# Compressed interaction network over embeddings with a three-layer dense top

A Trainium2 kernel in raw Bass, and a series of changes to it. Each change is traced through the code, then its result is given.

The kernel gathers 39 embedding tables for 512 rows, forms field products in 16 steps of 512 columns, and feeds the pooled results to a dense top. Each step is a list of units: VectorE multiplies replicated operands, PE accumulates the products into `acc0` or `acc1`, and ScalarE evacuates these accumulators with the bias. Some units are split: ScalarE rounds `z_full` into `z_head`, VectorE forms `z_tail`, and PE issues three matmuls per tile; the other units go through `z_whole`. Every engine but GpSimd takes its ring slots or counts from `Step.place`, and hand-written semaphores order all buffers. SyncE stores x1 to DRAM and reloads it replicated, while GpSimd performs the gathers.

## The inputs

The reference program's inputs, by name, type and shape:

~~~text
dense_ctx: float32 [512, 16]
ids: int32 [512, 39]
tbl_0: float32 [12500, 16]
tbl_1: float32 [1250, 16]
tbl_2: float32 [1250, 16]
tbl_3: float32 [1250, 16]
tbl_4: float32 [1250, 16]
tbl_5: float32 [1250, 16]
tbl_6: float32 [125000, 16]
tbl_7: float32 [1000, 16]
tbl_8: float32 [1250, 16]
tbl_9: float32 [12500, 16]
tbl_10: float32 [1250, 16]
tbl_11: float32 [125000, 16]
tbl_12: float32 [1000, 16]
tbl_13: float32 [125000, 16]
tbl_14: float32 [1000, 16]
tbl_15: float32 [12500, 16]
tbl_16: float32 [12500, 16]
tbl_17: float32 [125000, 16]
tbl_18: float32 [1000, 16]
tbl_19: float32 [125000, 16]
tbl_20: float32 [1250, 16]
tbl_21: float32 [1250, 16]
tbl_22: float32 [1000, 16]
tbl_23: float32 [1000, 16]
tbl_24: float32 [125000, 16]
tbl_25: float32 [12500, 16]
tbl_26: float32 [125000, 16]
tbl_27: float32 [12500, 16]
tbl_28: float32 [1250, 16]
tbl_29: float32 [125000, 16]
tbl_30: float32 [1250, 16]
tbl_31: float32 [12500, 16]
tbl_32: float32 [125000, 16]
tbl_33: float32 [1250, 16]
tbl_34: float32 [125000, 16]
tbl_35: float32 [125000, 16]
tbl_36: float32 [1250, 16]
tbl_37: float32 [1000, 16]
tbl_38: float32 [125000, 16]
W_top1: float32 [400, 512]
b_top1: float32 [512]
W_top2: float32 [512, 256]
b_top2: float32 [256]
W_top3: float32 [256, 1]
L0_rec_W0: float32 [128, 1521]
L0_rec_b0: float32 [128]
L0_rec_W1: float32 [128, 4992]
L0_rec_b1: float32 [128]
L0_rec_W2: float32 [128, 4992]
L0_rec_b2: float32 [128]
~~~

## The kernel

This version passes the check below.

~~~python
from contextlib import ExitStack
import concourse.bass as bass
from concourse import mybir
F32 = mybir.dt.float32
F32R = mybir.dt.float32r
I32 = mybir.dt.int32
U32 = mybir.dt.uint32
ALU = mybir.AluOpType
ACT = mybir.ActivationFunctionType
AX = mybir.AxisListType
P = 128
B, NF, D, H = 512, 39, 16, 128
CH = B // P
SPC = 4
STEPS = CH * SPC
N = B * D // STEPS
BS = N // D
JL, KL = 8, 16
NJ = 5
ND = (NF + 1) // 2
DPT = P // NF
NT0 = -(-ND // DPT)
NK1 = H // KL
ROWS_X0 = NF + ND - 1
JLAST = NF - (NJ - 1) * JL
GB = P // D
GRP = N // P
NG = NF + 1
L0_UNITS = [(t, min(2, NT0 - t)) for t in range(0, NT0, 2)]
def l0_rows(t):
    return NF * min(DPT, ND - DPT * t)
A_UNITS = [(J, K) for K in (0, 2) for J in range(NJ)]
B_UNITS = [(J, K) for K in (4, 6) for J in range(NJ)]
UNITS = ([("A", u) for u in A_UNITS] + [("B", u) for u in B_UNITS])
L0_FIRST = 7
for n_, u_ in enumerate(L0_UNITS):
    UNITS.insert(L0_FIRST + 2 * n_, ("L0", u_))
NU = len(UNITS)
L0_ALL = [i for i, (kind, _) in enumerate(UNITS) if kind == "L0"]
L0_LAST = L0_ALL[-1]
A_LAST = max(i for i, (kind, _) in enumerate(UNITS) if kind == "A")
B_FIRST = min(i for i, (kind, _) in enumerate(UNITS) if kind == "B")
SPLIT_MORE = [i for i in range(0, NU, 2) if i not in L0_ALL] + [21]
SPLIT_LESS = [i for i in SPLIT_MORE if i not in (16, 21)]
def is_split(i, q):
    return i in (SPLIT_MORE if q % SPC < 2 else SPLIT_LESS)
def units_before(q, split):
    return sum(is_split(i, step) == split for step in range(q) for i in range(NU))
SPLIT_PER_CHUNK = units_before(SPC, True)
WHOLE_PER_CHUNK = units_before(SPC, False)
RING_W = 4
RING_F = 2
RING_S = 3
assert SPLIT_PER_CHUNK % RING_S == 0 and SPLIT_PER_CHUNK % RING_F == 0 and WHOLE_PER_CHUNK % RING_W == 0
class Step:
    def __init__(self, c, q, has_next=True):
        self.c, self.q, self.has_next = c, q, has_next
        self.static = isinstance(c, int)
    def count(self, per_step, const):
        return self.c * (SPC * per_step) + (per_step * self.q + const)
    def units(self):
        if self.q == -1:
            return L0_ALL
        rest = [i for i in range(NU) if i not in L0_ALL]
        if not self.has_next:
            return rest
        if self.static and self.c * SPC + self.q == 0:
            return L0_ALL + rest
        return list(range(NU))
    def place(self, i, split, through=0):
        order = self.units()
        upto = order if i is None else order[:order.index(i) + through]
        before = sum(is_split(u, self.q) == split for u in upto)
        if self.q == -1:
            return before, before
        per = SPLIT_PER_CHUNK if split else WHOLE_PER_CHUNK
        const = before + units_before(self.q, split) + sum(is_split(u, -1) == split for u in L0_ALL)
        return self.c * per + const, const
    def done(self, i, split):
        return self.place(i, split, 1)[0]
def wait(eng, sem, value):
    if isinstance(value, int) and value <= 0:
        return
    eng.wait_ge(sem, value)
def build(nc, dense_ctx, ids, tables, w_top1, b_top1, w_top2, b_top2, w_top3, w0, b0, w1, b1, w2, b2,
          ident_in, mask_in, out):
    ctx = ExitStack()
    with ctx:
        def sb(name, shape, dt=F32):
            return ctx.enter_context(nc.sbuf_tensor(name, shape, dt))
        def ps(name):
            return ctx.enter_context(nc.psum_tensor(name, [P, 512], F32))
        def sem(name):
            return ctx.enter_context(nc.semaphore(name))
        x0_dram = nc.dram_tensor("x0_scratch", [ROWS_X0, B * D], F32).ap()
        x1_dram = nc.dram_tensor("x1_scratch", [STEPS, H, N], F32).ap()
        l1_split, l1_whole = ([(u[0], u[1] + m) for i, (kind, u) in enumerate(UNITS) if kind != "L0"
                               and split in (is_split(i, 0), is_split(i, 2)) for m in range(2)]
                              for split in (True, False))
        l1_split.sort(key=lambda t: t[0] == NJ - 1)
        l1_whole.sort(key=lambda t: t[0] == NJ - 1)
        w1_head = sb("w1_head", [P, len(l1_split), H], F32R)
        w1_tail = sb("w1_tail", [P, len(l1_split), H], F32R)
        w1_whole = sb("w1_whole", [P, len(l1_whole), H])
        w0_tiles = sb("w0_tiles", [P, NT0, H])
        w2_tiles = sb("w2_tiles", [P, NF, H])
        ident = sb("ident", [P, P])
        mask = sb("mask", [P, GB])
        bias = sb("bias", [P, 3])
        bias16 = sb("bias16", [P, 1])
        bias_top = sb("bias_top", [P, 6])
        wt3 = sb("wt3", [P, 2])
        g_sum = sb("g_sum", [P, NG, P])
        raw = g_sum[:, 0:NF, :].rearrange("p a b -> p (a b)")
        rep_j = sb("rep_j", [P, 2, NJ, N])
        rep_l0 = sb("rep_l0", [P, 1 + NT0, N])
        rep_x1 = sb("rep_x1", [P, NK1, N])
        z_whole = sb("z_whole", [P, RING_W, 2, N])
        z_bytes = z_whole[:].rearrange("p r t n -> p (r t n)")
        w0_raw = z_bytes[:, 0:NF * NF]
        w0_sym = z_bytes[:, 2048:2048 + ND * NF].rearrange("p (d j) -> p d j", d=ND)
        z_full = sb("z_full", [P, RING_F, 2, N])
        z_head = sb("z_head", [P, RING_S, 2, N], F32R)
        z_tail = sb("z_tail", [P, RING_S, 2, N], F32R)
        idx = sb("idx", [P, NF], I32)
        emb = sb("emb", [P, NF, D])
        x0_sb = sb("x0_sb", [P, P * D])
        x0_p = sb("x0_p", [P, CH * GRP, NF])
        x0_blk = sb("x0_blk", [P, GRP, NG, GB])
        x1_sb = sb("x1_sb", [P, N])
        x2_sb = sb("x2_sb", [P, N])
        x2_p = sb("x2_p", [P, GRP, H])
        z0 = sb("z0", [P, B])
        z1 = sb("z1", [P, B])
        wt1 = rep_j[:, 0, 0:4, :]
        wt2 = rep_l0[:].rearrange("p a n -> p (a n)")[:, 0:4 * 256].rearrange("p (t m) -> p t m", t=4)
        dense = rep_l0[:, 2, 0:CH * 16].rearrange("p (c f) -> p c f", c=CH)
        dense_t = rep_l0[0:16, 3]
        h1 = rep_x1[:, 0:4, :]
        h2 = rep_x1[:, 4:6, :]
        z2 = rep_x1[:, 6, :]
        y_sb = x1_sb[0:1, :]
        acc1 = [ps("acc1_even"), ps("acc1_odd")]
        acc0 = ps("acc0")
        turn_x2_ps = ps("turn_x2")
        turn_x0 = ps("turn_x0")
        g_ps = [ps("g_even"), ps("g_odd")]
        z2_ps = ps("z2_ps")
        h1_ps = [acc1[0], acc0, turn_x0, acc1[1]]
        ld_const, ld_w0, ld_w1, ld_w2, ld_top = sem("ld_const"), sem("ld_w0"), sem("ld_w1"), sem("ld_w2"), sem("ld_top")
        ld_dense = sem("ld_dense")
        ld_idx, ld_idx_first, gathered = sem("ld_idx"), sem("ld_idx_first"), sem("gathered")
        x0_stored, x1_stored = sem("x0_stored"), sem("x1_stored")
        first_stored, ld_first, ld_second = sem("first_stored"), sem("ld_first"), sem("ld_second")
        ld_rep_j = [sem("ld_rep_j_even"), sem("ld_rep_j_odd")]
        ld_rep_l0, ld_x1_a, ld_x1_b = sem("ld_rep_l0"), sem("ld_x1_a"), sem("ld_x1_b")
        out_stored = sem("out_stored")
        sp_passed, pe_passed, pool_passed = sem("sp_passed"), sem("pe_passed"), sem("pool_passed")
        w0_staged, w_turned, w_copied, w_tailed = (sem("w0_staged"), sem("w_turned"),
                                                              sem("w_copied"), sem("w_tailed"))
        b2_scaled = sem("b2_scaled")
        whole_ready, whole_used = sem("whole_ready"), sem("whole_used")
        full_ready, head_ready, tail_ready, split_used = (sem("full_ready"), sem("head_ready"), sem("tail_ready"),
                                                          sem("split_used"))
        x1_made, x2_made, z0_made = sem("x1_made"), sem("x2_made"), sem("z0_made")
        emb_turned, x0_made, x0_zeroed, x0_turned, x0p_made = (sem("emb_turned"), sem("x0_made"), sem("x0_zeroed"),
                                                               sem("x0_turned"), sem("x0p_made"))
        blk_ones, blk_made, x2_turned, x2p_made = sem("blk_ones"), sem("blk_made"), sem("x2_turned"), sem("x2p_made")
        g_summed, g_made, z1_made, z2_summed, z2_made = (sem("g_summed"), sem("g_made"), sem("z1_made"),
                                                         sem("z2_summed"), sem("z2_made"))
        dense_turned, dense_made = sem("dense_turned"), sem("dense_made")
        h1_summed, h1_made, h2_summed, h2_made, y_summed, y_made = (
            sem("h1_summed"), sem("h1_made"), sem("h2_summed"), sem("h2_made"), sem("y_summed"), sem("y_made"))
        w1_view = raw.rearrange("h (j k) -> h j k", j=NF).rearrange("h j (l g) -> h j l g", g=NK1)
        turns = []
        def w1_source(J, K):
            return w1_view[:, J * JL:min(J * JL + JL, NF), :, K]
        for a, b_ in ((0, 4), (4, NT0 - 1), (NT0 - 1, NT0)):
            srcs = [w0_sym[:, DPT * t:min(DPT * t + DPT, ND), :].rearrange("p d j -> p (d j)") for t in range(a, b_)]
            turns.append((srcs, l0_rows(a), "w0", a))
        for kind, tiles in (("split", l1_split), ("whole", l1_whole)):
            a = 0
            while a < len(tiles):
                rows = JLAST * KL if tiles[a][0] == NJ - 1 else P
                b_ = a
                while b_ < len(tiles) and b_ - a < 4 and (tiles[b_][0] == NJ - 1) == (rows < P):
                    b_ += 1
                turns.append(([w1_source(*t) for t in tiles[a:b_]], rows, kind, a))
                a = b_
        last_w1_turn = len(turns)
        for a in range(0, NF, 4):
            js = list(range(a, min(a + 4, NF)))
            turns.append(([raw[:, j * H:(j + 1) * H] for j in js], P, "w2", a))
        turn_bank = [turn_x2_ps, g_ps[0], g_ps[1], z2_ps]
        first_bank = [turn_x2_ps, g_ps[0], g_ps[1], turn_x0]
        splits_upto = [sum(t[2] == "split" for t in turns[:g + 1]) for g in range(len(turns))]
        def turn_dst(kind, rows, a, n):
            dst = {"w0": w0_tiles, "split": w1_head, "whole": w1_whole, "w2": w2_tiles}[kind]
            return dst[0:rows, a:a + n, :]
        PE_TURN_X2, PE_G = 5, (9, 12, 14, 16)
        PE_EMB = (3, 8, 13, 18)
        PE_X0P = {3: (7, 12, 17), 4: (7,)}
        PE_DENSE = 10
        PE_Z2 = 18
        Z2_PER_UNIT = 4
        PE_Z2_END = PE_Z2 + -(-NF // Z2_PER_UNIT) - NU
        TAIL_LAG = 2
        DVE_LAG = 7
        LAG = 3
        def x0_parts(bank, part):
            dst = x0_sb[0:NF, :].rearrange("j (b d) -> j b d", d=D)[:, :, 4 * part:4 * part + 4]
            return dst.rearrange("j b m -> j m b"), bank[0:NF, :].rearrange("j (m b) -> j m b", m=4)
        def x0p_part(q, n):
            return PE_X0P[q].index(n) + (0 if q == 3 else len(PE_X0P[3]))
        def used(eng, st, i):
            split = is_split(i, st.q)
            wait(eng, split_used if split else whole_used, st.done(i, split))
        def k_rows(J):
            return JLAST * KL if J == NJ - 1 else P
        block = ctx.enter_context(nc.Block())
        @block.sync
        def _(sp):
            def settle():
                sp.sem_inc(sp_passed, 1)
            sp.dma_start(idx[:], ids[0:P, :]).then_inc(ld_idx_first, 16)
            sp.dma_start(ident[:], ident_in).then_inc(ld_const, 16)
            sp.dma_start(mask[:], mask_in).then_inc(ld_const, 16)
            for i, b_ in enumerate((b0, b1, b2)):
                sp.dma_start(bias[:, i:i + 1], b_.rearrange("(p o) -> p o", o=1)).then_inc(ld_const, 16)
            sp.dma_start(w0_raw, w0).then_inc(ld_w0, 16)
            sp.dma_start(raw, w1).then_inc(ld_w1, 16)
            def store_x0(c, cols, semaphore):
                dst = bass.ds(c * (P * D) + cols.start, cols.stop - cols.start)
                sp.dma_start(x0_dram[0:NF, dst], x0_sb[0:NF, cols]).then_inc(semaphore, 16)
                sp.dma_start(x0_dram[NF:ROWS_X0, dst], x0_sb[0:ROWS_X0 - NF, cols]).then_inc(semaphore, 16)
            def load_rep_j(st):
                settle()
                cols = bass.ds(st.count(N, 0), N)
                for J in range(NJ):
                    src = x0_dram[J * JL:(J + 1) * JL, cols].unsqueeze(1).to_broadcast([JL, KL, N])
                    sp.dma_start(rep_j[:, st.q % 2, J], src).then_inc(ld_rep_j[st.q % 2], 16)
            def load_rep_l0(st, tiles, semaphore):
                settle()
                for t in tiles:
                    first = DPT * max(t - 1, 0)
                    n = min(DPT, ND - first)
                    rows = x0_dram[first:first + NF, bass.ds(st.count(N, 0), N)]
                    src = bass.AP(tensor=rows.tensor, offset=rows.offset, dep_tracking_offset=rows.dep_tracking_offset,
                                  ap=[[B * D if t > 0 else 0, n], [B * D, NF], [1, N]])
                    sp.dma_start(rep_l0[0:n * NF, t], src).then_inc(semaphore, 16)
            def mults_done(st, i):
                settle()
                wait(sp, whole_ready, st.done(i, False))
                settle()
                wait(sp, full_ready, st.done(i, True))
                settle()
            def load_x1(st, half, semaphore):
                settle()
                src = x1_dram[bass.ds(st.count(1, 0), 1)].rearrange("s (l g) n -> (s l) g n", g=NK1)
                src = src[:, half * 4:half * 4 + 4, :].rearrange("l g n -> l (g n)").unsqueeze(0).to_broadcast([JL, KL, 4 * N])
                sp.dma_start(rep_x1[:, half * 4:half * 4 + 4, :], src).then_inc(semaphore, 16)
            def store_x1(st):
                wait(sp, x1_made, st.count(1, 1))
                settle()
                dst = x1_dram[bass.ds(st.count(1, 0), 1)].rearrange("s k n -> (s k) n")
                sp.dma_start(dst, x1_sb[:]).then_inc(x1_stored, 16)
                wait(sp, x1_stored, st.count(16, 16))
                settle()
            for t in range(2):
                sp.dma_start(wt3[:, t:t + 1], w_top3[t * P:(t + 1) * P]).then_inc(ld_dense, 16)
            for t in range(6):
                b_ = b_top1[t * P:(t + 1) * P] if t < 4 else b_top2[(t - 4) * P:(t - 3) * P]
                sp.dma_start(bias_top[:, t:t + 1], b_.rearrange("(p o) -> p o", o=1)).then_inc(ld_dense, 16)
            sp.wait_ge(w_turned, last_w1_turn)
            sp.dma_start(raw, w2).then_inc(ld_w2, 16)
            sp.wait_ge(x0_made, 4)
            store_x0(0, slice(0, N), first_stored)
            sp.wait_ge(first_stored, 32)
            load_rep_l0(Step(0, 0), range(3), ld_first)
            load_rep_l0(Step(0, 0), range(3, 5), ld_second)
            load_rep_l0(Step(0, 0), range(5, 1 + NT0), ld_rep_l0)
            store_x0(0, slice(N, P * D), x0_stored)
            load_rep_j(Step(0, 0))
            sp.wait_ge(x0_stored, 32)
            mults_done(Step(0, -1), None)
            load_rep_l0(Step(0, 1), range(1 + NT0), ld_rep_l0)
            store_x1(Step(0, 0))
            load_x1(Step(0, 0), 0, ld_x1_a)
            load_x1(Step(0, 0), 1, ld_x1_b)
            load_rep_j(Step(0, 1))
            store_x1(Step(0, 1))
            mults_done(Step(0, 0), A_LAST)
            load_x1(Step(0, 1), 0, ld_x1_a)
            def step(c, q, has_next=True, chunk_after=False):
                st, prev, nxt = Step(c, q, has_next), Step(c, q - 1), Step(c, q + 1)
                mults_done(prev, None)
                if not has_next:
                    load_x1(st, 1, ld_x1_b)
                    sp.dma_start(wt1[:, 0:3, :], w_top1[0:3 * P].rearrange("(t p) m -> p t m", p=P)).then_inc(ld_top, 16)
                    sp.dma_start(wt1[0:16, 3, :], w_top1[3 * P:3 * P + 16]).then_inc(ld_top, 16)
                    sp.dma_start(wt2, w_top2.rearrange("(t p) m -> p t m", p=P)).then_inc(ld_top, 16)
                    sp.dma_start(dense, dense_ctx.rearrange("(c p) f -> p c f", p=P)).then_inc(ld_top, 16)
                    return
                if q == 3 and chunk_after:
                    wait(sp, x0_stored, c * 32 + 64)
                load_rep_l0(nxt, range(1 + NT0), ld_rep_l0)
                load_x1(st, 1, ld_x1_b)
                load_rep_j(nxt)
                store_x1(nxt)
                mults_done(st, A_LAST)
                load_x1(nxt, 0, ld_x1_a)
                if q == 2 and chunk_after:
                    wait(sp, x0_made, c * 4 + 8)
                    settle()
                    store_x0(c + 1, slice(0, P * D), x0_stored)
            step(0, 1)
            with sp.Fori(0, CH - 1) as c:
                for q in range(2, 6):
                    step(c, q, chunk_after=True)
            for q in range(2, 4):
                step(CH - 1, q, has_next=q < 3)
            sp.wait_ge(y_made, 1)
            sp.dma_start(out.rearrange("b o -> o b"), y_sb).then_inc(out_stored, 16)
            sp.wait_ge(out_stored, 16)
        @block.gpsimd
        def _(pool):
            def gather(c):
                if isinstance(c, int) and c == 0:
                    pool.wait_ge(ld_idx_first, 16)
                else:
                    pool.wait_ge(gathered, c * (16 * NF))
                    pool.dma_start(idx[:], ids[bass.ds(c * P, P), :]).then_inc(ld_idx, 16)
                    pool.wait_ge(ld_idx, c * 16)
                    pool.wait_ge(emb_turned, c * 4)
                pool.sem_inc(pool_passed, 1)
                for f in range(NF):
                    pool.indirect_dma_start(
                        out=emb[:, f, :], out_offset=None, in_=tables[f],
                        in_offset=bass.IndirectOffsetOnAxis(ap=idx[:, f:f + 1].bitcast(U32), axis=0)
                    ).then_inc(gathered, 16)
            gather(0)
            with pool.Fori(1, CH) as c:
                gather(c)
        @block.tensor
        def _(pe):
            turned = [0]
            def turn_weights(g):
                srcs, rows, kind, _ = turns[g]
                if g >= len(turn_bank):
                    old = g - len(turn_bank)
                    pe.wait_ge(w_copied, old + 1)
                    wait(pe, w_tailed, splits_upto[old])
                for m, src in enumerate(srcs):
                    mm = pe.transpose(turn_bank[g % len(turn_bank)][0:rows, m * P:(m + 1) * P], src, ident[:])
                mm.then_inc(w_turned, 1)
            def turn_first(part):
                for m in range(4):
                    mm = pe.transpose(first_bank[part][0:NF, m * P:(m + 1) * P], emb[:, :, 4 * part + m], ident[:])
                mm.then_inc(emb_turned, 1)
            def turn_emb(c, part):
                if part == 0:
                    pe.wait_ge(gathered, c * (16 * NF) + 16 * NF)
                    wait(pe, x0p_made, c * 4)
                wait(pe, x0_made, c * 4 + part)
                pe.sem_inc(pe_passed, 1)
                for m in range(4):
                    mm = pe.transpose(turn_x0[0:NF, m * P:(m + 1) * P], emb[:, :, 4 * part + m], ident[:])
                mm.then_inc(emb_turned, 1)
            def turn_x0p(c, part):
                if part == 0:
                    pe.wait_ge(x0_made, c * 4 + 4)
                wait(pe, x0p_made, c * 4 + part)
                for m in range(GRP):
                    g = part * GRP + m
                    mm = pe.transpose(turn_x0[:, m * P:(m + 1) * P], x0_sb[:, g * P:(g + 1) * P], ident[:])
                mm.then_inc(x0_turned, 1)
            def unit(st, i):
                kind, u = UNITS[i]
                split = is_split(i, st.q)
                count, at = st.place(i, split)
                slot = at % (RING_S if split else RING_W)
                wait(pe, tail_ready if split else whole_ready, count + 1)
                if kind == "L0":
                    tiles = [(w0_tiles[0:l0_rows(t), t], l0_rows(t), t == 0, t == NT0 - 1)
                             for t in range(u[0], u[0] + u[1])]
                    acc = acc0
                    if i == L0_FIRST:
                        wait(pe, x1_made, st.count(1, 1))
                else:
                    J, K = u
                    tiles = []
                    for m in range(2):
                        r, first = k_rows(J), i == 0 and m == 0
                        last = i == NU - 1 and m == 1
                        if split:
                            n = l1_split.index((J, K + m))
                            tiles.append(((w1_head[0:r, n], w1_tail[0:r, n]), r, first, last))
                        else:
                            tiles.append((w1_whole[0:r, l1_whole.index((J, K + m))], r, first, last))
                    acc = acc1[st.q % 2]
                    if i == 0:
                        wait(pe, x2_made, st.count(1, -1))
                for m, (w, r, first, last) in enumerate(tiles):
                    if split:
                        head, tail = z_head[0:r, slot, m], z_tail[0:r, slot, m]
                        pe.matmul(acc[:], w[0], head, start=first, stop=False)
                        pe.matmul(acc[:], w[0], tail, start=False, stop=False)
                        mm = pe.matmul(acc[:], w[1], head, start=False, stop=last)
                    else:
                        mm = pe.matmul(acc[:], w, z_whole[0:r, slot, m], start=first, stop=last)
                mm.then_inc(split_used if split else whole_used, 1)
            def turn_x2(st):
                wait(pe, x2_made, st.count(1, 1))
                wait(pe, x2p_made, st.count(1, 0))
                for g in range(GRP):
                    mm = pe.transpose(turn_x2_ps[:, g * P:(g + 1) * P], x2_sb[:, g * P:(g + 1) * P], ident[:])
                mm.then_inc(x2_turned, 1)
            def g_products(st, groups):
                if groups[0] == 0:
                    wait(pe, x2p_made, st.count(1, 1))
                    wait(pe, blk_made, st.count(1, 1))
                for g in groups:
                    if g >= 2:
                        pe.wait_ge(g_made, st.count(GRP, g - 1))
                    pe.matmul(g_ps[g % 2][:, 0:NG * GB], x2_p[:, g], x0_blk[:, g].rearrange("p j b -> p (j b)"),
                              start=True, stop=True).then_inc(g_summed, 1)
            def l2_products(c, js):
                if js[0] == 0:
                    wait(pe, g_made, c * (GRP * SPC) + GRP * SPC)
                for j in js:
                    mm = pe.matmul(z2_ps[:, bass.ds(c * P, P)], w2_tiles[:, j], g_sum[:, j, :], start=j == 0, stop=j == NF - 1)
                if js[-1] == NF - 1:
                    mm.then_inc(z2_summed, 1)
            def step(c, q, has_next=True, chunk_next=None):
                st, prev = Step(c, q, has_next), Step(c, q - 1)
                for n, i in enumerate(st.units()):
                    if not has_next and n == PE_DENSE:
                        pe.wait_ge(ld_top, 16 * 4)
                        for m in range(CH):
                            mm = pe.transpose(turn_x0[0:16, m * P:(m + 1) * P], dense[:, m], ident[:])
                        mm.then_inc(dense_turned, 1)
                    if not (st.static and c * SPC + q == 0):
                        if n == PE_TURN_X2:
                            turn_x2(prev)
                        if n in PE_G:
                            g_products(prev, (PE_G.index(n),))
                    if q == 2 and chunk_next is not None and n in PE_EMB:
                        turn_emb(chunk_next, PE_EMB.index(n))
                    if chunk_next is not None and n in PE_X0P.get(q, ()):
                        turn_x0p(chunk_next, x0p_part(q, n))
                    if q in (4, 5):
                        first = (n - PE_Z2 + (q - 4) * NU) * Z2_PER_UNIT
                        if 0 <= first < NF:
                            l2_products(c, range(first, min(first + Z2_PER_UNIT, NF)))
                    unit(st, i)
            pe.wait_ge(ld_const, 16 * 5)
            pe.wait_ge(w0_staged, 2 * ND - 1)
            for g in range(last_w1_turn):
                if turns[g][2] != "w0":
                    pe.wait_ge(ld_w1, 16)
                turn_weights(g)
            pe.wait_ge(ld_w2, 16)
            for g in range(last_w1_turn, len(turns)):
                turn_weights(g)
            pe.wait_ge(ld_dense, 16 * 8)
            pe.wait_ge(w_copied, len(turns))
            wait(pe, w_tailed, splits_upto[-1])
            pe.wait_ge(gathered, 16 * NF)
            for part in range(4):
                turn_first(part)
            first = Step(0, -1)
            for i in first.units():
                unit(first, i)
            for part in range(SPC):
                turn_x0p(0, part)
            step(0, 0)
            step(0, 1)
            with pe.Fori(0, CH - 1) as c:
                for q in range(2, 6):
                    step(c, q, chunk_next=c + 1)
            for q in range(2, 4):
                step(CH - 1, q, has_next=q < 3)
            last = Step(CH - 1, 3, False)
            def top1(m, t, **flags):
                rhs = (z0[:], z1[:], z2, dense_t)[t]
                w = wt1[0:16, 3, m * P:(m + 1) * P] if t == 3 else wt1[:, t, m * P:(m + 1) * P]
                return pe.matmul(h1_ps[m][:], w, rhs, **{"start": False, "stop": False, **flags})
            pe.wait_ge(z0_made, STEPS)
            pe.wait_ge(dense_made, 1)
            top1(0, 3, start=True)
            top1(0, 0)
            turn_x2(last)
            top1(1, 3, start=True)
            top1(1, 0)
            g_products(last, (0, 1))
            top1(2, 3, start=True)
            top1(2, 0)
            g_products(last, (2, 3))
            top1(3, 3, start=True)
            top1(3, 0)
            pe.wait_ge(z1_made, CH)
            for m in range(4):
                top1(m, 1)
            l2_products(CH - 1, range(NF))
            pe.wait_ge(z2_made, 1)
            for m in range(4):
                top1(m, 2, stop=True).then_inc(h1_summed, 1)
            for t in range(4):
                pe.wait_ge(h1_made, t + 1)
                for m in range(2):
                    mm = pe.matmul(g_ps[m][:], wt2[:, t, m * P:(m + 1) * P], h1[:, t], start=t == 0, stop=t == 3)
                    if t == 3:
                        mm.then_inc(h2_summed, 1)
            for t in range(2):
                pe.wait_ge(h2_made, t + 1)
                mm = pe.matmul(turn_x2_ps[0:1, :], wt3[:, t:t + 1], h2[:, t], start=t == 0, stop=t == 1)
            mm.then_inc(y_summed, 1)
        @block.vector
        def _(dve):
            nc.vector.memset(x0_sb[:], 0.0).then_inc(x0_zeroed, 1)
            dve.wait_ge(ld_w0, 16)
            def diagonal(start, n):
                return w0_raw[:, start:start + (NF + 1) * (n - 1) + 1:NF + 1]
            nc.vector.tensor_copy(w0_sym[:, 0, :], diagonal(0, NF)).then_inc(w0_staged, 1)
            for d in range(1, ND):
                nc.vector.tensor_tensor(w0_sym[:, d, 0:NF - d], diagonal(d, NF - d), diagonal(NF * d, NF - d),
                                        ALU.add).then_inc(w0_staged, 1)
                nc.vector.tensor_tensor(w0_sym[:, d, NF - d:NF], diagonal(NF * (NF - d), d), diagonal(NF - d, d),
                                        ALU.add).then_inc(w0_staged, 1)
            dve.wait_ge(ld_const, 16 * 5)
            nc.vector.tensor_scalar(bias16[:], bias[:, 2:3], float(D), None, ALU.mult).then_inc(b2_scaled, 1)
            for g in range(GRP):
                nc.vector.tensor_copy(x0_blk[:, g, NF, :], mask[:]).then_inc(blk_ones, 1)
            n = 0
            for g, (srcs, rows, kind, a) in enumerate(turns):
                if kind == "split":
                    dve.wait_ge(w_copied, g + 1)
                    m = len(srcs)
                    nc.vector.tensor_tensor(
                        w1_tail[0:rows, a:a + m], turn_bank[g % len(turn_bank)][0:rows, 0:m * P].rearrange(
                            "p (t h) -> p t h", t=m),
                        w1_head[0:rows, a:a + m].bitcast(F32), ALU.subtract).then_inc(w_tailed, 1)
            def operands(st, i):
                kind, u = UNITS[i]
                if kind == "L0":
                    t, n = u
                    r = l0_rows(t)
                    return rep_l0[0:r, 0:1].to_broadcast([r, n, N]), rep_l0[0:r, 1 + t:1 + t + n]
                J, K = u
                return rep_j[:, st.q % 2, J:J + 1].to_broadcast([P, 2, N]), rep_x1[:, K:K + 2]
            def tail(st, i):
                count, at = st.place(i, True)
                slot = at % RING_S
                dve.wait_ge(head_ready, count + 1)
                wait(dve, split_used, count + (1 - RING_S))
                nc.vector.tensor_tensor(z_tail[:, slot], z_full[:, at % RING_F],
                                        z_head[:, slot].bitcast(F32), ALU.subtract).then_inc(tail_ready, 1)
            def product(st, i):
                split = is_split(i, st.q)
                count, at = st.place(i, split)
                slot = at % (RING_F if split else RING_W)
                if st.q == -1 and i == L0_FIRST:
                    dve.wait_ge(ld_first, 16 * 3)
                elif st.q == -1 and UNITS[i][1] == L0_UNITS[1]:
                    dve.wait_ge(ld_second, 16 * 2)
                elif st.q == -1 and UNITS[i][1] == L0_UNITS[2]:
                    dve.wait_ge(ld_rep_l0, 16 * (NT0 - 4))
                elif i == L0_FIRST:
                    dve.wait_ge(ld_rep_l0, st.count(16 * (1 + NT0), 32 * (1 + NT0) - 16 * 5))
                if i == 0:
                    dve.wait_ge(ld_rep_j[st.q % 2], st.c * (16 * NJ * SPC // 2) + 16 * NJ * (st.q // 2 + 1))
                    dve.wait_ge(ld_x1_a, st.count(16, 16))
                if i == B_FIRST:
                    dve.wait_ge(ld_x1_b, st.count(16, 16))
                in0, in1 = operands(st, i)
                rows, tiles = in0.shape[0], in0.shape[1]
                if split:
                    wait(dve, tail_ready, count + (1 - RING_F))
                    nc.vector.tensor_tensor(z_full[:, slot], in0, in1, ALU.mult).then_inc(full_ready, 1)
                else:
                    wait(dve, whole_used, count + (1 - RING_W))
                    nc.vector.tensor_tensor(z_whole[0:rows, slot, 0:tiles], in0, in1, ALU.mult).then_inc(whole_ready, 1)
            def sum_x1(st):
                dve.wait_ge(x1_made, st.count(1, 1))
                nc.vector.tensor_reduce(z0[:, bass.ds(st.count(BS, 0), BS)], x1_sb[:].rearrange("p (b d) -> p b d", d=D),
                                        AX.X, ALU.add).then_inc(z0_made, 1)
            def step(c, q, has_next=True):
                st = Step(c, q, has_next)
                late = []
                order = st.units()
                for n, i in enumerate(order):
                    if is_split(i, q) and len(late) == RING_F:
                        tail(st, late.pop(0))
                    product(st, i)
                    if late and (order.index(late[0]) <= n - TAIL_LAG):
                        tail(st, late.pop(0))
                    if is_split(i, q):
                        late.append(i)
                    if st.static and c * SPC + q == 0 and n == order.index(L0_LAST):
                        sum_x1(st)
                    if has_next and q >= 0 and n == order.index(L0_LAST) + DVE_LAG:
                        sum_x1(Step(c, q + 1))
                for i in late:
                    tail(st, i)
            for part in (1, 3):
                dve.wait_ge(emb_turned, part + 1)
                dst, src = x0_parts(first_bank[part], part)
                nc.vector.tensor_copy(dst, src).then_inc(x0_made, 1)
            dve.wait_ge(w_turned, sum(t[2] == "w0" for t in turns))
            step(0, -1)
            step(0, 0)
            step(0, 1)
            with dve.Fori(0, CH - 1) as c:
                for q in range(2, 6):
                    step(c, q)
            for q in range(2, 4):
                step(CH - 1, q, has_next=q < 3)
        @block.scalar
        def _(act):
            act.wait_ge(ld_const, 16 * 5)
            def copy_turned(g):
                srcs, rows, kind, a = turns[g]
                act.wait_ge(w_turned, g + 1)
                m = len(srcs)
                nc.scalar.activation(turn_dst(kind, rows, a, m),
                                     turn_bank[g % len(turn_bank)][0:rows, 0:m * P].rearrange("p (t h) -> p t h", t=m),
                                     ACT.Copy).then_inc(w_copied, 1)
            def copy_emb(c, part):
                if part == 0:
                    wait(act, x0_stored, c * 32)
                    wait(act, x0_turned, c * SPC)
                act.wait_ge(emb_turned, c * 4 + (part + 1))
                dst, src = x0_parts(turn_x0, part)
                nc.scalar.activation(dst, src, ACT.Copy).then_inc(x0_made, 1)
            def copy_x0p(c, part):
                act.wait_ge(x0_turned, c * SPC + (part + 1))
                nc.scalar.activation(x0_p[:, part * GRP:(part + 1) * GRP, :],
                                     turn_x0[:].rearrange("p (g j) -> p g j", g=GRP)[:, :, 0:NF],
                                     ACT.Copy).then_inc(x0p_made, 1)
            def make_x1(st):
                used(act, Step(st.c, st.q - 1), L0_LAST)
                wait(act, x1_stored, st.count(16, 0))
                wait(act, z0_made, st.count(1, 0))
                nc.scalar.activation(x1_sb[:], acc0[:], ACT.Identity, bias=bias[:, 0:1]).then_inc(x1_made, 1)
            def make_x2(st):
                used(act, st, NU - 1)
                wait(act, x2_turned, st.count(1, 0))
                nc.scalar.activation(x2_sb[:], acc1[st.q % 2][:], ACT.Identity, bias=bias[:, 1:2]).then_inc(x2_made, 1)
            def make_blk(st):
                wait(act, g_summed, st.count(GRP, 0))
                part = st.q % SPC
                act.wait_ge(x0p_made, st.count(1, SPC - part))
                for b_ in range(GB):
                    ins = nc.scalar.activation(x0_blk[:, :, 0:NF, b_], x0_p[:, part * GRP:(part + 1) * GRP, :], ACT.Copy,
                                               scale=mask[:, b_:b_ + 1])
                ins.then_inc(blk_made, 1)
            def make_x2p(st):
                act.wait_ge(x2_turned, st.count(1, 1))
                wait(act, g_summed, st.count(GRP, 0))
                nc.scalar.activation(x2_p[:], turn_x2_ps[:].rearrange("p (g h) -> p g h", g=GRP),
                                     ACT.Copy).then_inc(x2p_made, 1)
            def copy_g(st, groups):
                if st.q % SPC == 0 and groups[0] == 0:
                    assert PE_Z2_END <= PE_G[0]
                    wait(act, z2_summed, st.c + st.q // SPC)
                for g in groups:
                    act.wait_ge(g_summed, st.count(GRP, g + 1))
                    b_ = (st.q % SPC) * BS + g * GB
                    nc.scalar.activation(g_sum[:, :, b_:b_ + GB],
                                         g_ps[g % 2][:, 0:NG * GB].rearrange("p (j b) -> p j b", b=GB),
                                         ACT.Copy).then_inc(g_made, 1)
            def make_z1(c):
                act.wait_ge(g_made, c * (SPC * GRP) + SPC * GRP)
                nc.scalar.activation(z1[:, bass.ds(c * P, P)], g_sum[:, NF, :], ACT.Copy).then_inc(z1_made, 1)
            def head(st, i):
                count, at = st.place(i, True)
                slot = at % RING_S
                act.wait_ge(full_ready, count + 1)
                wait(act, split_used, count + (1 - RING_S))
                nc.scalar.activation(z_head[:, slot], z_full[:, at % RING_F], ACT.Copy).then_inc(head_ready, 1)
            def step(c, q, has_next=True, chunk_next=None):
                st, prev = Step(c, q, has_next), Step(c, q - 1)
                first = st.static and c * SPC + q == 0
                order = st.units()
                for n, i in enumerate(order):
                    if is_split(i, q):
                        head(st, i)
                    if not first:
                        if n == 2:
                            make_x2(prev)
                        if n == 3:
                            make_blk(prev)
                        if n == PE_TURN_X2 + LAG:
                            make_x2p(prev)
                        if n - LAG in PE_G:
                            copy_g(prev, (PE_G.index(n - LAG),))
                    if q == 2 and chunk_next is not None and n - LAG in PE_EMB:
                        copy_emb(chunk_next, PE_EMB.index(n - LAG))
                    if chunk_next is not None and n - LAG in PE_X0P.get(q, ()):
                        copy_x0p(chunk_next, x0p_part(q, n - LAG))
                    if not has_next and n == PE_DENSE + LAG:
                        act.wait_ge(dense_turned, 1)
                        nc.scalar.activation(dense_t, turn_x0[0:16, :], ACT.Copy).then_inc(dense_made, 1)
                    if has_next and n == order.index(L0_LAST) + LAG:
                        make_x1(Step(c, q + 1))
                    if q == 4 and n == PE_G[-1] + LAG + 1:
                        make_z1(c)
            for g in range(len(turns)):
                copy_turned(g)
            act.wait_ge(x0_zeroed, 1)
            for part in (0, 2):
                act.wait_ge(emb_turned, part + 1)
                dst, src = x0_parts(first_bank[part], part)
                nc.scalar.activation(dst, src, ACT.Copy).then_inc(x0_made, 1)
            make_x1(Step(0, 0))
            for part in range(SPC):
                copy_x0p(0, part)
            act.wait_ge(blk_ones, GRP)
            act.wait_ge(b2_scaled, 1)
            step(0, 0)
            step(0, 1)
            with act.Fori(0, CH - 1) as c:
                for q in range(2, 6):
                    step(c, q, chunk_next=c + 1)
            for q in range(2, 4):
                step(CH - 1, q, has_next=q < 3)
            last = Step(CH - 1, 3, False)
            make_x2(last)
            make_blk(last)
            make_x2p(last)
            copy_g(last, (0, 1))
            copy_g(last, (2, 3))
            make_z1(CH - 1)
            act.wait_ge(z2_summed, CH)
            nc.scalar.activation(z2, z2_ps[:], ACT.Identity, bias=bias16[:]).then_inc(z2_made, 1)
            for t in range(4):
                act.wait_ge(h1_summed, t + 1)
                nc.scalar.activation(h1[:, t], h1_ps[t][:], ACT.Relu, bias=bias_top[:, t:t + 1]).then_inc(h1_made, 1)
            for t in range(2):
                act.wait_ge(h2_summed, t + 1)
                nc.scalar.activation(h2[:, t], g_ps[t][:], ACT.Relu, bias=bias_top[:, 4 + t:5 + t]).then_inc(h2_made, 1)
            act.wait_ge(y_summed, 1)
            nc.scalar.activation(y_sb, turn_x2_ps[0:1, :], ACT.Copy).then_inc(y_made, 1)
def kernel(**inputs):
    import numpy as _np
    import concourse.bacc as _bacc
    from concourse import mybir as _mybir
    from concourse.bass_utils import run_bass_kernel_spmd as _run
    nc = _bacc.Bacc("TRN2", target_bir_lowering=False, num_devices=1)
    arrays = {}
    def take(name, a):
        a = _np.ascontiguousarray(a)
        arrays[f"in_{name}"] = a
        return nc.dram_tensor(f"in_{name}", a.shape, _mybir.dt.from_np(a.dtype), kind="ExternalInput").ap()
    ap = {name: take(name, a) for name, a in inputs.items()}
    ident = take("ident", _np.eye(128, dtype=_np.float32))
    mask = take("mask", _np.repeat(_np.eye(8, dtype=_np.float32), 16, axis=0))
    out = nc.dram_tensor("out", (512, 1), _mybir.dt.float32, kind="ExternalOutput").ap()
    build(nc, ap["dense_ctx"], ap["ids"], [ap[f"tbl_{f}"] for f in range(39)], ap["W_top1"], ap["b_top1"],
          ap["W_top2"], ap["b_top2"], ap["W_top3"], ap["L0_rec_W0"], ap["L0_rec_b0"], ap["L0_rec_W1"],
          ap["L0_rec_b1"], ap["L0_rec_W2"], ap["L0_rec_b2"], ident, mask, out)
    r = _run(nc, [arrays], core_ids=[0])
    return r.results[0]["out"]
~~~

## The check

Each version is built for the chip and then run in the instruction-level simulator with its race detector on. The run must end, and the outputs must be finite and agree with the reference within bounds. A version can fail by a data race (a PSUM bank conflict among them), a semaphore race, a deadlock, NaN or inf, wrong values, a read of memory that it has not written, or a refusal by the build. The simulator fills memory that was never written with NaN and refuses most reads of bytes that still belong to an earlier tile.

## Change 1, to the kernel above

~~~diff
--- before.py
+++ after.py
@@ -123,6 +123,7 @@
         z_head = sb("z_head", [P, RING_S, 2, N], F32R)
         z_tail = sb("z_tail", [P, RING_S, 2, N], F32R)
         idx = sb("idx", [P, NF], I32)
+        summed = sb("summed", [P, D])
         emb = sb("emb", [P, NF, D])
         x0_sb = sb("x0_sb", [P, P * D])
         x0_p = sb("x0_p", [P, CH * GRP, NF])
@@ -197,16 +198,17 @@
         def turn_dst(kind, rows, a, n):
             dst = {"w0": w0_tiles, "split": w1_head, "whole": w1_whole, "w2": w2_tiles}[kind]
             return dst[0:rows, a:a + n, :]
-        PE_TURN_X2, PE_G = 5, (9, 12, 14, 16)
+        PE_TURN_X2, PE_G = 5, (9, 11, 13, 15)
         PE_EMB = (3, 8, 13, 18)
         PE_X0P = {3: (7, 12, 17), 4: (7,)}
+        SUM_PARTS = 8
         PE_DENSE = 10
         PE_Z2 = 18
         Z2_PER_UNIT = 4
         PE_Z2_END = PE_Z2 + -(-NF // Z2_PER_UNIT) - NU
         TAIL_LAG = 2
-        DVE_LAG = 7
-        LAG = 3
+        DVE_LAG = 5
+        LAG = 2
         def x0_parts(bank, part):
             dst = x0_sb[0:NF, :].rearrange("j (b d) -> j b d", d=D)[:, :, 4 * part:4 * part + 4]
             return dst.rearrange("j b m -> j m b"), bank[0:NF, :].rearrange("j (m b) -> j m b", m=4)
@@ -580,10 +582,6 @@
                 else:
                     wait(dve, whole_used, count + (1 - RING_W))
                     nc.vector.tensor_tensor(z_whole[0:rows, slot, 0:tiles], in0, in1, ALU.mult).then_inc(whole_ready, 1)
-            def sum_x1(st):
-                dve.wait_ge(x1_made, st.count(1, 1))
-                nc.vector.tensor_reduce(z0[:, bass.ds(st.count(BS, 0), BS)], x1_sb[:].rearrange("p (b d) -> p b d", d=D),
-                                        AX.X, ALU.add).then_inc(z0_made, 1)
             def step(c, q, has_next=True):
                 st = Step(c, q, has_next)
                 late = []
@@ -596,10 +594,6 @@
                         tail(st, late.pop(0))
                     if is_split(i, q):
                         late.append(i)
-                    if st.static and c * SPC + q == 0 and n == order.index(L0_LAST):
-                        sum_x1(st)
-                    if has_next and q >= 0 and n == order.index(L0_LAST) + DVE_LAG:
-                        sum_x1(Step(c, q + 1))
                 for i in late:
                     tail(st, i)
             for part in (1, 3):
@@ -642,6 +636,14 @@
                 wait(act, x1_stored, st.count(16, 0))
                 wait(act, z0_made, st.count(1, 0))
                 nc.scalar.activation(x1_sb[:], acc0[:], ACT.Identity, bias=bias[:, 0:1]).then_inc(x1_made, 1)
+            def sum_x1(st, part):
+                if part == 0:
+                    act.wait_ge(x1_made, st.count(1, 1))
+                for b_ in range(part * (BS // SUM_PARTS), (part + 1) * (BS // SUM_PARTS)):
+                    ins = nc.scalar.activation(summed[:], x1_sb[:, b_ * D:(b_ + 1) * D], ACT.Copy,
+                                               accum_out=z0[:, bass.ds(st.count(BS, b_), 1)])
+                if part == SUM_PARTS - 1:
+                    ins.then_inc(z0_made, 1)
             def make_x2(st):
                 used(act, st, NU - 1)
                 wait(act, x2_turned, st.count(1, 0))
@@ -703,6 +705,10 @@
                         nc.scalar.activation(dense_t, turn_x0[0:16, :], ACT.Copy).then_inc(dense_made, 1)
                     if has_next and n == order.index(L0_LAST) + LAG:
                         make_x1(Step(c, q + 1))
+                    if first and n < SUM_PARTS:
+                        sum_x1(st, n)
+                    if has_next and 0 <= n - (NU - SUM_PARTS) < SUM_PARTS:
+                        sum_x1(Step(c, q + 1), n - (NU - SUM_PARTS))
                     if q == 4 and n == PE_G[-1] + LAG + 1:
                         make_z1(c)
             for g in range(len(turns)):
~~~

The change moves the x1 reduction from `tensor_reduce` on VectorE to accumulating ScalarE activations in eight parts, interleaved with each step's units, and shortens `LAG`, `DVE_LAG` and the `PE_G` spacing. Two things are to be checked: whether successive writes of the scratch `summed` are ordered against one another, and whether each `z0_made` count awaited in `make_x1` is posted earlier in ScalarE's program order.

`summed` is one `[P, D]` buffer. `BS // SUM_PARTS` is 32 // 8 = 4, so each part issues four activations that all write `summed[:]`; only their `x1_sb` and `z0` columns differ. The one wait in `sum_x1` is `act.wait_ge(x1_made, st.count(1, 1))`, ahead of the first activation of part 0. The first three activations carry no increment and no wait stands between them. The second write of part 0, at n = 0 of `step(0, 0)`, is therefore unordered against the first: a write-after-write race. Nothing reads `summed`, so on a chip the sums in `z0` would not change; the race rule alone is broken.

In `step(0, 0)` the order starts with the four L0 units, so `order.index(L0_LAST) + LAG` is 3 + 2 = 5. There `make_x1(Step(0, 1))` awaits `z0_made` at 1, while the first increment belongs to part 7, at n = 7 on the same engine. ScalarE would block itself. This second fault, a deadlock, comes later: the race is met at n = 0.

Verdict: it fails with a data race.

Result: the version failed with a data race.

~~~text
RaceCondition: Single-core race (core 0)
WRITE(summed) without proper synchronization with prior op WRITE(summed) which is Activation instruction #33, but this WRITE is only synchronized with Activation instructions through #31.
Prior Instruction I-3476 : ACT Activation wait:S[x1_made]>=1 out=[dt.float32@summed_set:[[16, 128], [1, 16]], dt.float32@z0_set:[[512, 128], [1, 1]]] in=[dt.float32@x1_sb_set:[[512, 128], [1, 16]], 0, 1, 0] func=ActivationFunctionType.Copy 
Current Instruction I-3477 : ACT Activation out=[dt.float32@summed_set:[[16, 128], [1, 16]], dt.float32@z0_set+1:[[512, 128], [1, 1]]] in=[dt.float32@x1_sb_set+16:[[512, 128], [1, 16]], 0, 1, 0] func=ActivationFunctionType.Copy 
~~~

## Change 2, to the kernel above

~~~diff
--- before.py
+++ after.py
@@ -123,6 +123,7 @@
         z_head = sb("z_head", [P, RING_S, 2, N], F32R)
         z_tail = sb("z_tail", [P, RING_S, 2, N], F32R)
         idx = sb("idx", [P, NF], I32)
+        summed = sb("summed", [P, D])
         emb = sb("emb", [P, NF, D])
         x0_sb = sb("x0_sb", [P, P * D])
         x0_p = sb("x0_p", [P, CH * GRP, NF])
@@ -197,16 +198,17 @@
         def turn_dst(kind, rows, a, n):
             dst = {"w0": w0_tiles, "split": w1_head, "whole": w1_whole, "w2": w2_tiles}[kind]
             return dst[0:rows, a:a + n, :]
-        PE_TURN_X2, PE_G = 5, (9, 12, 14, 16)
+        PE_TURN_X2, PE_G = 5, (9, 11, 13, 15)
         PE_EMB = (3, 8, 13, 18)
         PE_X0P = {3: (7, 12, 17), 4: (7,)}
+        SUM_PARTS = 8
         PE_DENSE = 10
         PE_Z2 = 18
         Z2_PER_UNIT = 4
         PE_Z2_END = PE_Z2 + -(-NF // Z2_PER_UNIT) - NU
         TAIL_LAG = 2
-        DVE_LAG = 7
-        LAG = 3
+        DVE_LAG = 5
+        LAG = 2
         def x0_parts(bank, part):
             dst = x0_sb[0:NF, :].rearrange("j (b d) -> j b d", d=D)[:, :, 4 * part:4 * part + 4]
             return dst.rearrange("j b m -> j m b"), bank[0:NF, :].rearrange("j (m b) -> j m b", m=4)
@@ -580,10 +582,6 @@
                 else:
                     wait(dve, whole_used, count + (1 - RING_W))
                     nc.vector.tensor_tensor(z_whole[0:rows, slot, 0:tiles], in0, in1, ALU.mult).then_inc(whole_ready, 1)
-            def sum_x1(st):
-                dve.wait_ge(x1_made, st.count(1, 1))
-                nc.vector.tensor_reduce(z0[:, bass.ds(st.count(BS, 0), BS)], x1_sb[:].rearrange("p (b d) -> p b d", d=D),
-                                        AX.X, ALU.add).then_inc(z0_made, 1)
             def step(c, q, has_next=True):
                 st = Step(c, q, has_next)
                 late = []
@@ -596,10 +594,6 @@
                         tail(st, late.pop(0))
                     if is_split(i, q):
                         late.append(i)
-                    if st.static and c * SPC + q == 0 and n == order.index(L0_LAST):
-                        sum_x1(st)
-                    if has_next and q >= 0 and n == order.index(L0_LAST) + DVE_LAG:
-                        sum_x1(Step(c, q + 1))
                 for i in late:
                     tail(st, i)
             for part in (1, 3):
@@ -642,6 +636,14 @@
                 wait(act, x1_stored, st.count(16, 0))
                 wait(act, z0_made, st.count(1, 0))
                 nc.scalar.activation(x1_sb[:], acc0[:], ACT.Identity, bias=bias[:, 0:1]).then_inc(x1_made, 1)
+            def sum_x1(st, part):
+                if part == 0:
+                    act.wait_ge(x1_made, st.count(1, 1))
+                for b_ in range(part * (BS // SUM_PARTS), (part + 1) * (BS // SUM_PARTS)):
+                    ins = nc.scalar.activation(summed[:], x1_sb[:, b_ * D:(b_ + 1) * D], ACT.Copy,
+                                               accum_out=z0[:, bass.ds(st.count(BS, b_), 1)])
+                if part == SUM_PARTS - 1:
+                    ins.then_inc(z0_made, 1)
             def make_x2(st):
                 used(act, st, NU - 1)
                 wait(act, x2_turned, st.count(1, 0))
@@ -703,6 +705,8 @@
                         nc.scalar.activation(dense_t, turn_x0[0:16, :], ACT.Copy).then_inc(dense_made, 1)
                     if has_next and n == order.index(L0_LAST) + LAG:
                         make_x1(Step(c, q + 1))
+                    if has_next and 0 <= n - (NU - SUM_PARTS) < SUM_PARTS:
+                        sum_x1(Step(c, q + 1), n - (NU - SUM_PARTS))
                     if q == 4 and n == PE_G[-1] + LAG + 1:
                         make_z1(c)
             for g in range(len(turns)):
@@ -715,6 +719,8 @@
             make_x1(Step(0, 0))
             for part in range(SPC):
                 copy_x0p(0, part)
+            for part in range(SUM_PARTS):
+                sum_x1(Step(0, 0), part)
             act.wait_ge(blk_ones, GRP)
             act.wait_ge(b2_scaled, 1)
             step(0, 0)
~~~

The change moves the x1 reduction from VectorE to accumulating ScalarE activations, runs all parts for the first step before `step(0, 0)`, and shortens `LAG`, `DVE_LAG` and the `PE_G` spacing. Two things are to be checked: whether each `z0_made` count awaited in `make_x1` is posted earlier in ScalarE's program order, and whether successive writes of the scratch `summed` are ordered against one another.

`make_x1(st)` awaits `st.count(1, 0)`, which is 4c + q, and `sum_x1` increments `z0_made` once per step, in part 7. For `Step(0, 0)` the value is 0 and no wait is issued. All eight parts of that step then stand before `step(0, 0)`, so the count of 1 awaited at place 3 + 2 = 5 of `step(0, 0)` is already posted. In later steps `make_x1(Step(c, q + 1))` stands at 13 + 2 = 15 and awaits 4c + q + 1. One increment from the preamble and one from places 16 to 23 of each of the 4c + q earlier steps make exactly that number, all earlier in ScalarE's order.

`summed` is a single `[P, D]` buffer, and one part runs 32 // 8 = 4 activations, each with output `summed[:]`. Part 0 waits on `x1_made` once, before its first activation. Only the last activation of part 7 carries an increment. Between the first and second activation of the preamble's part 0 no semaphore stands, so the second write races with the first. Nothing reads `summed`; a chip's `z0` would be unharmed, but the detector's rule is broken.

Verdict: it fails with a data race.

Result: the version failed with a data race.

~~~text
RaceCondition: Single-core race (core 0)
WRITE(summed) without proper synchronization with prior op WRITE(summed) which is Activation instruction #33, but this WRITE is only synchronized with Activation instructions through #31.
Prior Instruction I-3474 : ACT Activation wait:S[x1_made]>=1 out=[dt.float32@summed_set:[[16, 128], [1, 16]], dt.float32@z0_set:[[512, 128], [1, 1]]] in=[dt.float32@x1_sb_set:[[512, 128], [1, 16]], 0, 1, 0] func=ActivationFunctionType.Copy 
Current Instruction I-3475 : ACT Activation out=[dt.float32@summed_set:[[16, 128], [1, 16]], dt.float32@z0_set+1:[[512, 128], [1, 1]]] in=[dt.float32@x1_sb_set+16:[[512, 128], [1, 16]], 0, 1, 0] func=ActivationFunctionType.Copy 
~~~

## Change 3, to the kernel above

~~~diff
--- before.py
+++ after.py
@@ -41,7 +41,7 @@
 A_LAST = max(i for i, (kind, _) in enumerate(UNITS) if kind == "A")
 B_FIRST = min(i for i, (kind, _) in enumerate(UNITS) if kind == "B")
 SPLIT_MORE = [i for i in range(0, NU, 2) if i not in L0_ALL] + [21]
-SPLIT_LESS = [i for i in SPLIT_MORE if i not in (16, 21)]
+SPLIT_LESS = [i for i in SPLIT_MORE if i not in (2, 21)]
 def is_split(i, q):
     return i in (SPLIT_MORE if q % SPC < 2 else SPLIT_LESS)
 def units_before(q, split):
@@ -197,7 +197,7 @@
         def turn_dst(kind, rows, a, n):
             dst = {"w0": w0_tiles, "split": w1_head, "whole": w1_whole, "w2": w2_tiles}[kind]
             return dst[0:rows, a:a + n, :]
-        PE_TURN_X2, PE_G = 5, (9, 12, 14, 16)
+        PE_TURN_X2, PE_G = 5, (9, 11, 13, 15)
         PE_EMB = (3, 8, 13, 18)
         PE_X0P = {3: (7, 12, 17), 4: (7,)}
         PE_DENSE = 10
@@ -205,8 +205,8 @@
         Z2_PER_UNIT = 4
         PE_Z2_END = PE_Z2 + -(-NF // Z2_PER_UNIT) - NU
         TAIL_LAG = 2
-        DVE_LAG = 7
-        LAG = 3
+        DVE_LAG = 5
+        LAG = 2
         def x0_parts(bank, part):
             dst = x0_sb[0:NF, :].rearrange("j (b d) -> j b d", d=D)[:, :, 4 * part:4 * part + 4]
             return dst.rearrange("j b m -> j m b"), bank[0:NF, :].rearrange("j (m b) -> j m b", m=4)
~~~

The change makes unit 2 instead of unit 16 whole in the steps that use `SPLIT_LESS`, and shortens `LAG`, `DVE_LAG` and the `PE_G` spacing. Two things are to be checked: whether the ring slots and semaphore counts from `place` agree across engines in every step, and whether each `g_ps` bank is copied by `copy_g` before `g_products` overwrites it, with no circular wait.

`SPLIT_MORE` has thirteen entries and `SPLIT_LESS`, without 2 and 21, has eleven. A chunk holds 2·13 + 2·11 = 48 split and 96 − 48 = 48 whole units. 48 divides by 3, 2 and 4, so `at` modulo each ring gives the same slot in every chunk. `product`, `tail`, `head` and `unit` all call `st.place(i, split)` for the same step. Unit 2 is split at q = 0 and whole at q = 2, so its tiles enter both `l1_split` and `l1_whole`. Slots and counts agree.

PE issues groups 0 to 3 at places 9, 11, 13 and 15; ScalarE copies them at 11, 13, 15 and 17. Groups 2 and 3 wait for `st.count(GRP, g - 1)`, the copies at 11 and 13. The next step's group 0 waits for `x2p_made`, posted at ScalarE's place 7 behind the old copies; the Trainium skill ("PSUM — Partial Sum Buffer") gives ScalarE a strict FIFO queue. `make_x1` at 15 needs PE's unit 13, and VectorE's `sum_x1` at 18 needs that `make_x1`. Each of these waits points to an earlier place, and the tail of unit 12, the last split unit ahead of 13, is issued at VectorE's place 14, so no circle forms.

Verdict: it passes the check.

Result: the version passed the check.

## Change 4, on top of change 3

~~~diff
--- before.py
+++ after.py
@@ -40,8 +40,8 @@
 L0_LAST = L0_ALL[-1]
 A_LAST = max(i for i, (kind, _) in enumerate(UNITS) if kind == "A")
 B_FIRST = min(i for i, (kind, _) in enumerate(UNITS) if kind == "B")
-SPLIT_MORE = [i for i in range(0, NU, 2) if i not in L0_ALL] + [21]
-SPLIT_LESS = [i for i in SPLIT_MORE if i not in (2, 21)]
+SPLIT_MORE = [i for i in range(0, NU, 2) if i not in L0_ALL] + [19]
+SPLIT_LESS = [i for i in SPLIT_MORE if i not in (20, 19)]
 def is_split(i, q):
     return i in (SPLIT_MORE if q % SPC < 2 else SPLIT_LESS)
 def units_before(q, split):
~~~

The change replaces unit 21 by unit 19 in `SPLIT_MORE` and makes units 19 and 20 the ones dropped in `SPLIT_LESS`. Two things are to be checked: whether VectorE's `late` queue issues each `tail` before its `z_full` slot is reused when units 18, 19 and 20 are all split, and whether the weight lists and ring counts match the new choice of units.

In a `SPLIT_MORE` step `late` is `[18]` after place 18, where `tail` of 16 was issued. At 19 the product is issued and `late` becomes `[18, 19]`. At 20 its length equals `RING_F`, so `tail` of 18 goes out before the product of 20, which reuses the `z_full` slot of 18 and waits for that tail through `tail_ready`. At 21 the tail of 19 follows, ahead of 22, which takes the slot of 19. At 22 the tail of 20 follows, and the closing loop issues the tail of 22. The tail of 18 waits for ScalarE's `head` of 18, which waits for the product of 18 and PE's earlier units and stands in ScalarE's stream behind work of earlier places. Every slot is drained before reuse.

`SPLIT_MORE` has 12 + 1 = 13 units and `SPLIT_LESS` 11, so a chunk has 48 split and 48 whole units, multiples of 3, 2 and 4. `l1_split` holds 26 tiles. `l1_whole` covers units 1, 3, 5, 15, 17, 19, 20, 21 and 23, which is 18 tiles. Units 19 and 20 lie in both lists, so each `index` call in PE's `unit` finds its tile.

Verdict: it passes the check.

Result: the version passed the check.

## Change 5, on top of change 4

~~~diff
--- before.py
+++ after.py
@@ -32,7 +32,7 @@
 A_UNITS = [(J, K) for K in (0, 2) for J in range(NJ)]
 B_UNITS = [(J, K) for K in (4, 6) for J in range(NJ)]
 UNITS = ([("A", u) for u in A_UNITS] + [("B", u) for u in B_UNITS])
-L0_FIRST = 7
+L0_FIRST = 8
 for n_, u_ in enumerate(L0_UNITS):
     UNITS.insert(L0_FIRST + 2 * n_, ("L0", u_))
 NU = len(UNITS)
@@ -40,8 +40,8 @@
 L0_LAST = L0_ALL[-1]
 A_LAST = max(i for i, (kind, _) in enumerate(UNITS) if kind == "A")
 B_FIRST = min(i for i, (kind, _) in enumerate(UNITS) if kind == "B")
-SPLIT_MORE = [i for i in range(0, NU, 2) if i not in L0_ALL] + [19]
-SPLIT_LESS = [i for i in SPLIT_MORE if i not in (20, 19)]
+SPLIT_LESS = [i for i in range(1, NU - 1, 2) if i not in L0_ALL]
+SPLIT_MORE = SPLIT_LESS + [4, 18]
 def is_split(i, q):
     return i in (SPLIT_MORE if q % SPC < 2 else SPLIT_LESS)
 def units_before(q, split):
@@ -201,8 +201,8 @@
         PE_EMB = (3, 8, 13, 18)
         PE_X0P = {3: (7, 12, 17), 4: (7,)}
         PE_DENSE = 10
-        PE_Z2 = 18
-        Z2_PER_UNIT = 4
+        PE_Z2 = 19
+        Z2_PER_UNIT = 3
         PE_Z2_END = PE_Z2 + -(-NF // Z2_PER_UNIT) - NU
         TAIL_LAG = 2
         DVE_LAG = 5
~~~

The change moves the L0 units one place later, splits the odd units below 23 plus, in `SPLIT_MORE`, units 4 and 18, and spreads the `l2_products` calls at three per unit. Two things are to be checked: whether `w1_head`, `w1_tail` and `w1_whole` hold the rows read for every unit with `J` equal to `NJ - 1`, and whether `l2_products` finishes reading `g_sum` before `copy_g` overwrites it.

With L0 units at 8, 10, 12 and 14, the units with `J` equal to 4 are 4, 11, 18 and 23. Units 4 and 18 are split only while `q % SPC < 2`, unit 11 is always split, and 23 is always whole. `l1_split` therefore ends, after its sort, with six such tiles (4, 11, 18) and `l1_whole` with six (4, 18, 23). The turn loop cuts a group where `J` changes to 4 and sets `rows` to 7·16 = 112. ScalarE and VectorE write `[0:rows]` of `w1_head`, `w1_whole` and `w1_tail`, and PE reads `[0:r]` with `r` from `k_rows(J)`, also 112. Every row read is written.

At three per unit the 39 products take 13 units: places 19 to 23 of q = 4 and 0 to 7 of q = 5. The last matmul, at place 7, increments `z2_summed` to c + 1. The next write of `g_sum` is `copy_g` of `Step(c, 4)` group 0, at ScalarE's place 9 + 2 = 11 of q = 5, and it awaits `st.c + st.q // SPC` = c + 1. PE's place 7 precedes its own `g_products` at 9, so the wait is satisfiable and the reads finish first.

Verdict: it passes the check.

Result: the version passed the check.

## Change 6, on top of change 3

~~~diff
--- before.py
+++ after.py
@@ -41,13 +41,14 @@
 A_LAST = max(i for i, (kind, _) in enumerate(UNITS) if kind == "A")
 B_FIRST = min(i for i, (kind, _) in enumerate(UNITS) if kind == "B")
 SPLIT_MORE = [i for i in range(0, NU, 2) if i not in L0_ALL] + [21]
-SPLIT_LESS = [i for i in SPLIT_MORE if i not in (2, 21)]
+SPLIT_LESS = [i for i in SPLIT_MORE if i not in (16, 21)]
 def is_split(i, q):
     return i in (SPLIT_MORE if q % SPC < 2 else SPLIT_LESS)
 def units_before(q, split):
     return sum(is_split(i, step) == split for step in range(q) for i in range(NU))
 SPLIT_PER_CHUNK = units_before(SPC, True)
 WHOLE_PER_CHUNK = units_before(SPC, False)
+SUM_PARTS = 8
 RING_W = 4
 RING_F = 2
 RING_S = 3
@@ -123,6 +124,7 @@
         z_head = sb("z_head", [P, RING_S, 2, N], F32R)
         z_tail = sb("z_tail", [P, RING_S, 2, N], F32R)
         idx = sb("idx", [P, NF], I32)
+        summed = sb("summed", [P, BS // SUM_PARTS, D])
         emb = sb("emb", [P, NF, D])
         x0_sb = sb("x0_sb", [P, P * D])
         x0_p = sb("x0_p", [P, CH * GRP, NF])
@@ -596,10 +598,6 @@
                         tail(st, late.pop(0))
                     if is_split(i, q):
                         late.append(i)
-                    if st.static and c * SPC + q == 0 and n == order.index(L0_LAST):
-                        sum_x1(st)
-                    if has_next and q >= 0 and n == order.index(L0_LAST) + DVE_LAG:
-                        sum_x1(Step(c, q + 1))
                 for i in late:
                     tail(st, i)
             for part in (1, 3):
@@ -640,8 +638,17 @@
             def make_x1(st):
                 used(act, Step(st.c, st.q - 1), L0_LAST)
                 wait(act, x1_stored, st.count(16, 0))
-                wait(act, z0_made, st.count(1, 0))
+                wait(act, z0_made, st.count(SUM_PARTS, 0))
                 nc.scalar.activation(x1_sb[:], acc0[:], ACT.Identity, bias=bias[:, 0:1]).then_inc(x1_made, 1)
+            def sum_x1(st, part):
+                if part == 0:
+                    act.wait_ge(x1_made, st.count(1, 1))
+                wait(act, z0_made, st.count(SUM_PARTS, part))
+                for m in range(BS // SUM_PARTS):
+                    b_ = part * (BS // SUM_PARTS) + m
+                    ins = nc.scalar.activation(summed[:, m], x1_sb[:, b_ * D:(b_ + 1) * D], ACT.Copy,
+                                               accum_out=z0[:, bass.ds(st.count(BS, b_), 1)])
+                ins.then_inc(z0_made, 1)
             def make_x2(st):
                 used(act, st, NU - 1)
                 wait(act, x2_turned, st.count(1, 0))
@@ -703,6 +710,8 @@
                         nc.scalar.activation(dense_t, turn_x0[0:16, :], ACT.Copy).then_inc(dense_made, 1)
                     if has_next and n == order.index(L0_LAST) + LAG:
                         make_x1(Step(c, q + 1))
+                    if has_next and 0 <= n - (NU - SUM_PARTS) < SUM_PARTS:
+                        sum_x1(Step(c, q + 1), n - (NU - SUM_PARTS))
                     if q == 4 and n == PE_G[-1] + LAG + 1:
                         make_z1(c)
             for g in range(len(turns)):
@@ -715,6 +724,8 @@
             make_x1(Step(0, 0))
             for part in range(SPC):
                 copy_x0p(0, part)
+            for part in range(SUM_PARTS):
+                sum_x1(Step(0, 0), part)
             act.wait_ge(blk_ones, GRP)
             act.wait_ge(b2_scaled, 1)
             step(0, 0)
~~~

The change drops unit 16 instead of unit 2 from `SPLIT_LESS` and moves the x1 reduction to ScalarE, with a `summed` slot per activation of a part and a `z0_made` increment per part. Two things are to be checked: whether the waits before PE's first read of `z0` cover every ScalarE write to it, and whether each `summed` slot's previous write has completed before it is written again.

PE's first read of `z0` is `top1(0, 0)`, behind `pe.wait_ge(z0_made, STEPS)` and `pe.wait_ge(dense_made, 1)`. ScalarE now increments `z0_made` 8·16 = 128 times, so the count of 16 covers only the first two steps. `dense_made` is posted by the `dense_t` activation at place 10 + 2 = 12 of the step with `has_next` false. Every `sum_x1` part comes earlier: eight before `step(0, 0)`, the rest under `has_next`, the last at place 23 of `step(CH - 1, 2, ...)`. The Trainium skill ("PSUM — Partial Sum Buffer") states that ScalarE's queue is strict FIFO and that an increment attached to an engine instruction fires on its completion. The `dense_made` wait therefore covers all 512 columns.

`summed` has `BS // SUM_PARTS` = 4 slots, and the four activations of a part write slots 0 to 3, all distinct. Slot m was last written in the preceding part. Before each part ScalarE executes `wait(act, z0_made, st.count(SUM_PARTS, part))`, which is 8 times the step plus `part`: exactly the number of earlier parts, each posted by its last activation. Every reuse is ordered.

Verdict: it passes the check.

Result: the version passed the check.

## Change 7, on top of change 6

~~~diff
--- before.py
+++ after.py
@@ -487,7 +487,7 @@
                 rhs = (z0[:], z1[:], z2, dense_t)[t]
                 w = wt1[0:16, 3, m * P:(m + 1) * P] if t == 3 else wt1[:, t, m * P:(m + 1) * P]
                 return pe.matmul(h1_ps[m][:], w, rhs, **{"start": False, "stop": False, **flags})
-            pe.wait_ge(z0_made, STEPS)
+            pe.wait_ge(z0_made, SUM_PARTS * STEPS)
             pe.wait_ge(dense_made, 1)
             top1(0, 3, start=True)
             top1(0, 0)
@@ -582,10 +582,6 @@
                 else:
                     wait(dve, whole_used, count + (1 - RING_W))
                     nc.vector.tensor_tensor(z_whole[0:rows, slot, 0:tiles], in0, in1, ALU.mult).then_inc(whole_ready, 1)
-            def sum_x1(st):
-                dve.wait_ge(x1_made, st.count(1, 1))
-                nc.vector.tensor_reduce(z0[:, bass.ds(st.count(BS, 0), BS)], x1_sb[:].rearrange("p (b d) -> p b d", d=D),
-                                        AX.X, ALU.add).then_inc(z0_made, 1)
             def step(c, q, has_next=True):
                 st = Step(c, q, has_next)
                 late = []
~~~

The change raises PE's wait on `z0_made` before the top layers from `STEPS` to `SUM_PARTS * STEPS` and deletes VectorE's `sum_x1`. Two things are to be checked: whether ScalarE posts exactly that many `z0_made` increments without depending on anything PE does after the wait, and whether no call to the deleted VectorE function remains.

ScalarE runs `sum_x1` for eight parts before `step(0, 0)` and for eight parts at places 16 to 23 of each step with `has_next`. There are 15 such steps, so the parts number 8 + 15·8 = 128, each ending in one `ins.then_inc(z0_made, 1)`. PE awaits `SUM_PARTS * STEPS` = 8·16 = 128, the exact total. The last part stands in `step(CH - 1, 2, ...)`. Its waits are `z0_made` at 15·8 + 7 = 127, from ScalarE's own earlier parts, and through part 0 `x1_made` at 16. That `make_x1` needs PE's L0 unit of the same step and the earlier x1 store. PE reaches the raised wait only after `step(CH - 1, 3)`, so all of this lies behind it and no circle arises.

The VectorE `step` of the version it starts from contains only `product`, `tail` and the `late` handling. The remaining `sum_x1` calls are in the scalar block, in its `step` and in its loop over `range(SUM_PARTS)`, and they bind to the function with parameters `st, part` defined in that block. The deleted VectorE definition had no caller.

Verdict: it passes the check.

Result: the version passed the check.
